# A change to a kernel

A Trainium2 kernel in raw Bass. Each change is traced through the code before it is run; then its result is given, and at the end why.

## The inputs

From the reference program:

~~~python
kernel_name = 'mk_dlrm_tower_d1_rec_r8_fd3d3f'
~~~

The reference program's inputs, by name, type and shape:

~~~text
dense_ctx: float32 [2048, 16]
ids: int32 [2048, 32]
tbl_0: float32 [1000, 64]
tbl_1: float32 [1000, 64]
tbl_2: float32 [1250, 64]
tbl_3: float32 [12500, 64]
tbl_4: float32 [1250, 64]
tbl_5: float32 [125000, 64]
tbl_6: float32 [125000, 64]
tbl_7: float32 [12500, 64]
tbl_8: float32 [12500, 64]
tbl_9: float32 [1250, 64]
tbl_10: float32 [1000, 64]
tbl_11: float32 [1250, 64]
tbl_12: float32 [1250, 64]
tbl_13: float32 [1250, 64]
tbl_14: float32 [12500, 64]
tbl_15: float32 [125000, 64]
tbl_16: float32 [1250, 64]
tbl_17: float32 [1250, 64]
tbl_18: float32 [1250, 64]
tbl_19: float32 [1000, 64]
tbl_20: float32 [1000, 64]
tbl_21: float32 [12500, 64]
tbl_22: float32 [12500, 64]
tbl_23: float32 [1000, 64]
tbl_24: float32 [12500, 64]
tbl_25: float32 [1000, 64]
tbl_26: float32 [1250, 64]
tbl_27: float32 [1250, 64]
tbl_28: float32 [1250, 64]
tbl_29: float32 [1250, 64]
tbl_30: float32 [1250, 64]
tbl_31: float32 [1250, 64]
W_top1: float32 [512, 512]
b_top1: float32 [512]
W_top2: float32 [512, 256]
b_top2: float32 [256]
W_top3: float32 [256, 1]
L0_rec_kernel: float32 [64, 496, 64]
~~~

## The kernel

This version passes the check below.

~~~python
from contextlib import ExitStack
import concourse.bass as bass
from concourse import mybir
F32 = mybir.dt.float32
F32R = mybir.dt.float32r
I32 = mybir.dt.int32
ALU = mybir.AluOpType
ACT = mybir.ActivationFunctionType
P = 128
BATCH, FIELDS, E = 2048, 32, 64
PAIRS = FIELDS * (FIELDS - 1) // 2
DENSE, H1, H2 = 16, 512, 256
CHUNK = 512
CHUNKS = BATCH // CHUNK
SUBS = CHUNK // P
GROUPS = FIELDS // 2
ROW_SLOTS = 4
SPLIT_SLOTS = 4
PROD_SLOTS = 4
STAGE_SLOTS = 3
STAGE_UNITS = 2
AHEAD = 5
DOUBLED_AHEAD = 2
EARLY_FIELDS = 11
KT = H1 // P
OT = H1 // P
HT = H2 // P
SEL_ROWS = 32
LAST_ROWS = SEL_ROWS - DENSE // 4
def plan_units():
    units = []
    for g in range(1, GROUPS):
        if g % 2:
            units.append(("diag", g // 2))
        units += [("full", a, g) for a in range(g)]
    return units
UNITS = plan_units()
NU = len(UNITS)
STAGES = NU // STAGE_UNITS
UNIT_AT = {u: n for n, u in enumerate(UNITS)}
def sum_plan():
    return [(n, x) for n, u in enumerate(UNITS) for x in range(1 if u[0] == "diag" else 2)]
SUMS = sum_plan()
PER_TILE = 4 * SEL_ROWS // 2
def pairs_of(n, x):
    u = UNITS[n]
    if u[0] == "diag":
        return [(4 * u[1], 4 * u[1] + 1), (4 * u[1] + 2, 4 * u[1] + 3)]
    return [(2 * u[1], 2 * u[2] + x), (2 * u[1] + 1, 2 * u[2] + x)]
def last_unit_of(f):
    if f % FIELDS == 0:
        return -1
    return UNIT_AT[("diag", f // 4)] if f % 4 == 1 else UNIT_AT[("full", f // 2 - 1, f // 2)]
def plan_events():
    events, f = [], AHEAD
    for n in range(NU):
        events.append(("unit", n))
        due = last_unit_of(f - SPLIT_SLOTS) + (1 if f > EARLY_FIELDS else 0)
        if f < FIELDS + AHEAD and due <= n and not late_pair(f, n):
            events.append(("prep", f))
            f += 1
    return events + [("prep", f) for f in range(f, FIELDS + AHEAD)]
def late_pair(f, n):
    return f >= FIELDS and n <= UNIT_AT[("full", (f - FIELDS) // 2, GROUPS - 1)] + 1
EVENTS = plan_events()
def plan_sums_at():
    at, issued = [], 0
    for kind, n in EVENTS:
        ready = sum(s[0] <= n - 2 for s in SUMS) if kind == "unit" else 0
        todo = []
        while ready - issued >= 4:
            todo += range(issued, issued + 4)
            issued += 4
        if kind == "unit" and issued < sum(s[0] <= n - PROD_SLOTS + 1 for s in SUMS):
            todo += range(issued, ready)
            issued = ready
        at.append(todo)
    return at, list(range(issued, len(SUMS)))
SUMS_AT, SUMS_LEFT = plan_sums_at()
def stage_target(n):
    return min(STAGES, 6 + 2 * n)
FIRST_STAGES = 6
STAGE_COLS = STAGE_UNITS * 2 * P
GROUP_OF = [2 * u[1] + 1 if u[0] == "diag" else u[2] for u in UNITS]
Z_LOADS = 5
MLP_LOADS = 2 + 4 + (CHUNKS - 1) * Z_LOADS
def tower_kernel(nc, ids, dense_t, k_units, w1, b1, w2, b2, w3, tables, y_out):
    ctx = ExitStack()
    with ctx:
        def sb(name, shape, dt=F32):
            return ctx.enter_context(nc.sbuf_tensor(name, shape, dt))
        def ps(name, shape):
            return ctx.enter_context(nc.psum_tensor(name, shape, F32))
        def sem(name):
            return ctx.enter_context(nc.semaphore(name))
        kw_at = -(-nc.sbuf_base // 32) * 32
        kw = sb("kw", [P, NU * 2 * P], F32R)
        x_pair = sb("x_pair", [P, GROUPS - 1, CHUNK])
        x_diag = sb("x_diag", [P, CHUNK])
        x_high = sb("x_high", [P, SPLIT_SLOTS, CHUNK], F32R)
        x_low = sb("x_low", [P, SPLIT_SLOTS, CHUNK], F32R)
        prod = sb("prod", [P, PROD_SLOTS, 2, CHUNK])
        rows = sb("rows", [P, ROW_SLOTS, SUBS, 2, E])
        k_raw_at = -(-nc.sbuf_base // 32) * 32
        k_raw = sb("k_raw", [P, STAGE_SLOTS, STAGE_UNITS * 2 * P])
        idx = sb("idx", [P, 2, FIELDS // 2 * SUBS], I32)
        ident = sb("ident", [P, P])
        sel = sb("sel", [P, 2 * SEL_ROWS])
        b1_sb = sb("b1_sb", [P, OT])
        b2_sb = sb("b2_sb", [P, HT])
        w3_sb = sb("w3_sb", [P, HT])
        z_out = nc.alloc_sbuf_tensor_at("z_out", [P, CHUNK], F32, offset=k_raw_at)
        taken = [kw_at]
        def over_kw(name, shape):
            t = nc.alloc_sbuf_tensor_at(name, shape, F32, offset=taken[0])
            n = 4
            for d in shape[1:]:
                n *= d
            taken[0] += n
            return t
        z_in = over_kw("z_in", [P, CHUNKS, KT, CHUNK])
        w1_sb = over_kw("w1_sb", [P, KT, H1])
        w2_sb = over_kw("w2_sb", [P, OT, H2])
        units_under_loads = -(-(taken[0] - kw_at) // (2 * P * 4))
        h1_sb = over_kw("h1_sb", [P, OT, CHUNK])
        h2_sb = over_kw("h2_sb", [P, HT, CHUNK])
        y_sb = over_kw("y_sb", [1, BATCH])
        assert taken[0] - kw_at <= NU * 2 * P * 4
        z_dram = nc.dram_tensor("z_scratch", [CHUNKS, KT, P, CHUNK], F32, kind="Internal").ap()
        t_ps = [ps(f"t_ps{i}", [P, 2, CHUNK]) for i in range(2)]
        z_ps = [ps(f"z_ps{i}", [P, CHUNK]) for i in range(2)]
        xt_ps = [ps(f"xt_ps{i}", [P, CHUNK]) for i in range(2)]
        idx_landed = [sem(f"idx_landed{i}") for i in range(2)]
        rows_landed = [sem(f"rows_landed{i}") for i in range(ROW_SLOTS)]
        k_landed = [sem(f"k_landed{i}") for i in range(STAGE_SLOTS)]
        small_landed = sem("small_landed")
        zeros_set = sem("zeros_set")
        ident_set = sem("ident_set")
        sel_zeros_set = sem("sel_zeros_set")
        sel_set = sem("sel_set")
        field_turn = sem("field_turn")
        rows_doubled = sem("rows_doubled")
        xt_ready = sem("xt_ready")
        x_copied = sem("x_copied")
        x_ready = sem("x_ready")
        k_high = sem("k_high")
        k_ready = sem("k_ready")
        t_ready = sem("t_ready")
        prod_ready = sem("prod_ready")
        prod_used = sem("prod_used")
        z_copied = sem("z_copied")
        z_stored = sem("z_stored")
        mlp_landed = sem("mlp_landed")
        z_last_landed = sem("z_last_landed")
        h1_summed = sem("h1_summed")
        h1_ready = sem("h1_ready")
        h2_summed = sem("h2_summed")
        h2_ready = sem("h2_ready")
        y_summed = sem("y_summed")
        y_ready = sem("y_ready")
        y_stored = sem("y_stored")
        block = ctx.enter_context(nc.Block())
        @block.sync
        def _(sp):
            def load_idx(c, half):
                sp.dma_start(idx[:, half, :], ids[c, half]).then_inc(idx_landed[half], 16)
            for half in range(2):
                load_idx(0, half)
            for s in range(STAGES):
                slot = s % STAGE_SLOTS
                if s >= STAGE_SLOTS:
                    sp.wait_ge(k_ready, s - STAGE_SLOTS + 1)
                src = k_units[:, s * STAGE_UNITS * 2 * P:(s + 1) * STAGE_UNITS * 2 * P]
                for half in range(2):
                    sp.dma_start(k_raw[64 * half:64 * half + 64, slot, :], src).then_inc(k_landed[slot], 16)
                if s == 4:
                    sp.dma_start(b1_sb[:, :], b1).then_inc(small_landed, 16)
                    sp.dma_start(b2_sb[:, :], b2).then_inc(small_landed, 16)
                    sp.dma_start(w3_sb[:, :], w3).then_inc(small_landed, 16)
            def store_z(c, k):
                sp.wait_ge(z_copied, c * KT + k + 1)
                sp.dma_start(z_dram[c, k], z_out[:, :]).then_inc(z_stored, 16)
            def next_idx(c, half):
                sp.wait_ge(rows_doubled, c * FIELDS + (half + 1) * (FIELDS // 2))
                load_idx(c + 1, half)
            def load_z(c, landed):
                sp.dma_start(z_in[:, c, 0:KT - 1, :], z_dram[c, 0:KT - 1].rearrange("k p b -> p k b")
                             ).then_inc(landed, 16)
                for q in range(4):
                    own = slice(SEL_ROWS * q, SEL_ROWS * q + LAST_ROWS)
                    sp.dma_start(z_in[own, c, KT - 1, :], z_dram[c, KT - 1, own, :]).then_inc(landed, 16)
            with sp.Fori(0, CHUNKS - 1) as c:
                store_z(c, 0)
                next_idx(c, 0)
                store_z(c, 1)
                store_z(c, 2)
                next_idx(c, 1)
                store_z(c, 3)
            store_z(CHUNKS - 1, 0)
            next_idx(CHUNKS - 1, 0)
            store_z(CHUNKS - 1, 1)
            sp.wait_ge(t_ready, (CHUNKS - 1) * NU + units_under_loads)
            sp.wait_ge(z_stored, (CHUNKS - 1) * KT * 16)
            sp.dma_start(w1_sb[:, :, :], w1).then_inc(mlp_landed, 16)
            sp.dma_start(w2_sb[:, :, :], w2).then_inc(mlp_landed, 16)
            for q in range(4):
                sp.dma_start(z_in[SEL_ROWS * q + LAST_ROWS:SEL_ROWS * (q + 1), :, KT - 1, :],
                             dense_t[q * (DENSE // 4):(q + 1) * (DENSE // 4), :].rearrange("d (c b) -> d c b", c=CHUNKS)
                             ).then_inc(mlp_landed, 16)
            for c in range(CHUNKS - 1):
                load_z(c, mlp_landed)
            store_z(CHUNKS - 1, 2)
            store_z(CHUNKS - 1, 3)
            sp.wait_ge(z_stored, CHUNKS * KT * 16)
            load_z(CHUNKS - 1, z_last_landed)
            sp.wait_ge(y_ready, CHUNKS)
            sp.dma_start(y_out, y_sb[:, :]).then_inc(y_stored, 16)
            sp.wait_ge(y_stored, 16)
        @block.gpsimd
        def _(pool):
            nc.gpsimd.memset(ident[:, :], 0.0).then_inc(zeros_set, 1)
            pool.wait_ge(zeros_set, 1)
            nc.gpsimd.affine_select(out=ident[:, :], in_=ident[:, :], compare_op=ALU.not_equal, fill=1.0,
                                    base=0, pattern=[[-1, P]], channel_multiplier=1).then_inc(ident_set, 1)
            def gather(c, f, first):
                half, at = f // (FIELDS // 2), f % (FIELDS // 2)
                if at == 0:
                    pool.wait_ge(idx_landed[half], c * 16 + 16)
                if not first or f >= ROW_SLOTS:
                    pool.wait_ge(xt_ready, c * FIELDS + f - ROW_SLOTS + 1)
                pool.sem_inc(field_turn, 1)
                for t in range(SUBS):
                    nc.gpsimd.indirect_dma_start(
                        out=rows[:, f % ROW_SLOTS, t, 0, :], out_offset=None, in_=tables[f],
                        in_offset=bass.IndirectOffsetOnAxis(ap=idx[:, half, at * SUBS + t:at * SUBS + t + 1], axis=0),
                    ).then_inc(rows_landed[f % ROW_SLOTS], 16)
            for f in range(FIELDS):
                gather(0, f, True)
            with pool.Fori(1, CHUNKS) as c:
                for f in range(FIELDS):
                    gather(c, f, False)
            for f in range(AHEAD + DOUBLED_AHEAD):
                gather(CHUNKS, f, False)
        @block.scalar
        def _(act):
            def double_rows(c, f):
                gathers = (c * (FIELDS // ROW_SLOTS) + f // ROW_SLOTS + 1) * SUBS
                act.wait_ge(rows_landed[f % ROW_SLOTS], gathers * 16)
                nc.scalar.activation(rows[:, f % ROW_SLOTS, :, 1, :], rows[:, f % ROW_SLOTS, :, 0, :],
                                     ACT.Copy).then_inc(rows_doubled, 1)
            def split_high(s):
                act.wait_ge(k_landed[s % STAGE_SLOTS], 32 * (s // STAGE_SLOTS + 1))
                nc.scalar.activation(kw[:, s * STAGE_COLS:(s + 1) * STAGE_COLS], k_raw[:, s % STAGE_SLOTS, :],
                                     ACT.Copy).then_inc(k_high, 1)
            def copy_field(c, f):
                act.wait_ge(xt_ready, c * FIELDS + f + 1)
                xt, g = xt_ps[f % 2], f % FIELDS // 2
                if f % 4 == 2:
                    if f >= AHEAD:
                        act.wait_ge(prod_ready, c * NU + UNIT_AT[("diag", f // 4 - 1)] + 1)
                    act.wait_ge(x_copied, c * FIELDS + f - 1)
                    nc.scalar.activation(x_diag[0:64, :], x_pair[0:64, g - 1, :], ACT.Copy)
                    nc.scalar.activation(x_diag[64:128, :], xt[64:128, :], ACT.Copy)
                side = slice(64, 128) if f % 2 else slice(0, 64)
                if f >= FIELDS:
                    act.wait_ge(prod_ready, c * NU + UNIT_AT[("full", g, GROUPS - 1)] + 1)
                if f % FIELDS == 0:
                    nc.scalar.activation(x_pair[side, g, :], xt[side, :], ACT.Copy).then_inc(x_copied, 1)
                    return
                if g < GROUPS - 1:
                    nc.scalar.activation(x_pair[side, g, :], xt[side, :], ACT.Copy)
                if f >= AHEAD and (f - SPLIT_SLOTS) % FIELDS:
                    act.wait_ge(t_ready, c * NU + last_unit_of(f - SPLIT_SLOTS) + 1)
                nc.scalar.activation(x_high[:, f % SPLIT_SLOTS, :], xt[:, :], ACT.Copy).then_inc(x_copied, 1)
            def copy_z(c, k, first):
                last_sum = min((k + 1) * PER_TILE, len(SUMS)) - 1
                act.wait_ge(prod_used, c * NU + SUMS[last_sum][0] + 1)
                if first and k == 0:
                    act.wait_ge(k_ready, STAGES)
                if not first or k >= 1:
                    act.wait_ge(z_stored, (c * KT + k) * 16)
                nc.scalar.activation(z_out[:, :], z_ps[k % 2][:, :], ACT.Copy).then_inc(z_copied, 1)
            def chunk(c, first):
                staged, issued, copied = FIRST_STAGES, 0, 0
                for todo, (kind, n) in zip(SUMS_AT, EVENTS):
                    if kind == "unit":
                        while first and staged < stage_target(n):
                            split_high(staged)
                            staged += 1
                    else:
                        copy_field(c, n)
                        double_rows(c, n + DOUBLED_AHEAD)
                    if copied < (issued - 1) // PER_TILE:
                        copy_z(c, copied, first)
                        copied += 1
                    issued += len(todo)
                for k in range(copied, KT):
                    copy_z(c, k, first)
            for f in range(DOUBLED_AHEAD):
                double_rows(0, f)
            for s in range(FIRST_STAGES):
                split_high(s)
            for f in range(AHEAD):
                copy_field(0, f)
                double_rows(0, f + DOUBLED_AHEAD)
            chunk(0, True)
            with act.Fori(1, CHUNKS) as c:
                chunk(c, False)
            def relu_1(n, first):
                for o in range(OT):
                    act.wait_ge(h1_summed, n * OT + o + 1)
                    if not first and o == 0:
                        act.wait_ge(h2_summed, n * HT)
                    nc.scalar.activation(h1_sb[:, o, :], t_ps[o // 2][:, o % 2, :], ACT.Relu,
                                         bias=b1_sb[:, o:o + 1]).then_inc(h1_ready, 1)
            def relu_2(n, first):
                for o in range(HT):
                    act.wait_ge(h2_summed, n * HT + o + 1)
                    if not first and o == 0:
                        act.wait_ge(y_summed, n)
                    nc.scalar.activation(h2_sb[:, o, :], z_ps[o][:, :], ACT.Relu,
                                         bias=b2_sb[:, o:o + 1]).then_inc(h2_ready, 1)
            act.wait_ge(small_landed, 48)
            relu_1(0, True)
            relu_2(0, True)
            with act.Fori(1, CHUNKS - 1) as n:
                relu_1(n, False)
                relu_2(n, False)
            relu_1(CHUNKS - 1, False)
            relu_2(CHUNKS - 1, False)
        @block.vector
        def _(dve):
            def split_low(s):
                cols = slice(s * STAGE_COLS, (s + 1) * STAGE_COLS)
                dve.wait_ge(k_high, s + 1)
                nc.vector.tensor_tensor(kw[64:128, cols], k_raw[64:128, s % STAGE_SLOTS, :],
                                        kw[64:128, cols].bitcast(F32), ALU.subtract).then_inc(k_ready, 1)
            def low_part(c, f):
                dve.wait_ge(x_copied, c * FIELDS + f + 1)
                if f % FIELDS == 0:
                    dve.sem_inc(x_ready, 1)
                    return
                slot = f % SPLIT_SLOTS
                nc.vector.tensor_tensor(x_low[:, slot, :], xt_ps[f % 2][:, :], x_high[:, slot, :].bitcast(F32),
                                        ALU.subtract).then_inc(x_ready, 1)
            def multiply(c, n, first):
                dve.wait_ge(t_ready, c * NU + n + 1)
                if not first or n >= PROD_SLOTS:
                    dve.wait_ge(prod_used, c * NU + n - PROD_SLOTS + 1)
                if UNITS[n][0] == "diag":
                    nc.vector.tensor_tensor(prod[:, n % PROD_SLOTS, 0, :], t_ps[n % 2][:, 0, :], x_diag[:, :],
                                            ALU.mult).then_inc(prod_ready, 1)
                else:
                    x_i = x_pair[:, UNITS[n][1]:UNITS[n][1] + 1, :].to_broadcast([P, 2, CHUNK])
                    nc.vector.tensor_tensor(prod[:, n % PROD_SLOTS, :, :], t_ps[n % 2][:, :, :], x_i,
                                            ALU.mult).then_inc(prod_ready, 1)
            def chunk(c, first):
                staged = FIRST_STAGES
                for kind, n in EVENTS:
                    if kind == "unit":
                        while first and staged < stage_target(n):
                            split_low(staged)
                            staged += 1
                        multiply(c, n, first)
                    else:
                        low_part(c, n)
            nc.vector.memset(sel[:, :], 0.0).then_inc(sel_zeros_set, 1)
            dve.wait_ge(sel_zeros_set, 1)
            nc.vector.memset(sel[0:64, SEL_ROWS - 2:SEL_ROWS - 1], 1.0).then_inc(sel_set, 1)
            nc.vector.memset(sel[64:128, SEL_ROWS - 1:SEL_ROWS], 1.0).then_inc(sel_set, 1)
            for s in range(FIRST_STAGES):
                split_low(s)
            for f in range(AHEAD):
                low_part(0, f)
            chunk(0, True)
            with dve.Fori(1, CHUNKS) as c:
                chunk(c, False)
            with dve.Fori(0, CHUNKS) as n:
                dve.wait_ge(y_summed, n + 1)
                nc.vector.tensor_copy(y_sb[0:1, bass.ds(n * CHUNK, CHUNK)], xt_ps[0][0:1, :]).then_inc(y_ready, 1)
        @block.tensor
        def _(pe):
            def transpose(c, f, first):
                pe.wait_ge(rows_doubled, c * FIELDS + f + 1)
                if not first or f >= 2:
                    pe.wait_ge(x_ready, c * FIELDS + f - 1)
                for t in range(SUBS):
                    last = nc.tensor.transpose(xt_ps[f % 2][:, t * P:(t + 1) * P],
                                               rows[:, f % ROW_SLOTS, t, :, :].rearrange("p a e -> p (a e)"),
                                               ident[:, :])
                last.then_inc(xt_ready, 1)
            def contract(c, n, first):
                u = UNITS[n]
                if not first or n >= 2:
                    pe.wait_ge(prod_ready, c * NU + n - 1)
                if n == 0 or GROUP_OF[n] != GROUP_OF[n - 1]:
                    pe.wait_ge(x_ready, c * FIELDS + 2 * GROUP_OF[n] + 2)
                if first and n % STAGE_UNITS == 0:
                    pe.wait_ge(k_ready, n // STAGE_UNITS + 1)
                for x in range(2):
                    k_part = kw[:, (2 * n + x) * P:(2 * n + x + 1) * P]
                    diag = u[0] == "diag"
                    out = t_ps[n % 2][:, 0 if diag else x, :]
                    slot = (4 * u[1] + 1 + 2 * x if diag else 2 * u[2] + x) % SPLIT_SLOTS
                    nc.tensor.matmul(out, k_part, x_high[:, slot, :], start=not (diag and x), stop=False)
                    last = nc.tensor.matmul(out, k_part, x_low[:, slot, :], start=False, stop=not (diag and not x))
                last.then_inc(t_ready, 1)
            def sum_over_e(c, m, first):
                n, x = SUMS[m]
                k, q, r = m // PER_TILE, m % 4, m % PER_TILE // 4
                if m % PER_TILE == 0 and not (first and k < 2):
                    pe.wait_ge(z_copied, c * KT + k - 1)
                if x == 0:
                    pe.wait_ge(prod_ready, c * NU + n + 1)
                mm = nc.tensor.matmul(z_ps[k % 2][SEL_ROWS * q:SEL_ROWS * (q + 1), :],
                                      sel[:, SEL_ROWS - 2 - 2 * r:2 * SEL_ROWS - 2 - 2 * r], prod[:, n % PROD_SLOTS, x, :],
                                      start=r == 0, stop=m + 4 >= len(SUMS) or r == PER_TILE // 4 - 1)
                if m == len(SUMS) - 1 or SUMS[m + 1][0] != n:
                    mm.then_inc(prod_used, 1)
            def chunk(c, first):
                for todo, (kind, n) in zip(SUMS_AT, EVENTS):
                    if kind == "unit":
                        contract(c, n, first)
                    else:
                        transpose(c, n, first)
                    for m in todo:
                        sum_over_e(c, m, first)
                for m in SUMS_LEFT:
                    sum_over_e(c, m, first)
            pe.wait_ge(ident_set, 1)
            pe.wait_ge(sel_set, 2)
            for f in range(AHEAD):
                transpose(0, f, True)
            chunk(0, True)
            with pe.Fori(1, CHUNKS) as c:
                chunk(c, False)
            def layer_1(n, first):
                for o in range(OT):
                    if not first:
                        pe.wait_ge(h1_ready, (n - 1) * OT + o + 1)
                    for k in range(KT):
                        last = nc.tensor.matmul(t_ps[o // 2][:, o % 2, :], w1_sb[:, k, o * P:(o + 1) * P],
                                                z_in[:, n, k, :], start=k == 0, stop=k == KT - 1)
                    last.then_inc(h1_summed, 1)
            def layer_2(n, first):
                pe.wait_ge(h1_ready, (n + 1) * OT)
                for o in range(HT):
                    if not first:
                        pe.wait_ge(h2_ready, (n - 1) * HT + o + 1)
                    for k in range(OT):
                        last = nc.tensor.matmul(z_ps[o][:, :], w2_sb[:, k, o * P:(o + 1) * P], h1_sb[:, k, :],
                                                start=k == 0, stop=k == OT - 1)
                    last.then_inc(h2_summed, 1)
            def layer_3(n, first):
                pe.wait_ge(h2_ready, (n + 1) * HT)
                if not first:
                    pe.wait_ge(y_ready, n)
                for k in range(HT):
                    last = nc.tensor.matmul(xt_ps[0][0:1, :], w3_sb[:, k:k + 1], h2_sb[:, k, :],
                                            start=k == 0, stop=k == HT - 1)
                last.then_inc(y_summed, 1)
            pe.wait_ge(mlp_landed, 16 * MLP_LOADS)
            pe.wait_ge(z_copied, CHUNKS * KT)
            pe.wait_ge(x_ready, CHUNKS * FIELDS + AHEAD)
            pe.wait_ge(small_landed, 48)
            layer_1(0, True)
            layer_1(1, False)
            layer_2(0, True)
            layer_3(0, True)
            with pe.Fori(2, CHUNKS - 1) as n:
                layer_1(n, False)
                layer_2(n - 1, False)
                layer_3(n - 1, False)
            pe.wait_ge(z_last_landed, 16 * Z_LOADS)
            layer_1(CHUNKS - 1, False)
            for n in range(CHUNKS - 2, CHUNKS):
                layer_2(n, False)
                layer_3(n, False)
def kernel(**inputs):
    import numpy as np
    import concourse.bacc as bacc
    from concourse.bass_utils import run_bass_kernel_spmd
    ids = np.asarray(inputs["ids"])
    by_chunk = ids.reshape(CHUNKS, SUBS, P, 2, FIELDS // 2).transpose(0, 3, 2, 4, 1)
    by_chunk = by_chunk.reshape(CHUNKS, 2, P, FIELDS // 2 * SUBS)
    by_chunk = np.concatenate([by_chunk, by_chunk[:1]], axis=0)
    pair_at = {}
    for n, (i, j) in enumerate(zip(*np.triu_indices(FIELDS, k=1))):
        pair_at[int(i), int(j)] = n
    k = np.asarray(inputs["L0_rec_kernel"])
    k_units = np.zeros((E, NU, 2, 2, E), k.dtype)
    for n, u in enumerate(UNITS):
        if u[0] == "diag":
            for x, pair in enumerate(pairs_of(n, 0)):
                k_units[:, n, x, x] = k[:, pair_at[pair]]
        else:
            for x in range(2):
                for y, pair in enumerate(pairs_of(n, x)):
                    k_units[:, n, x, y] = k[:, pair_at[pair]]
    w1 = np.asarray(inputs["W_top1"])
    order = np.zeros((KT, 4, SEL_ROWS), np.int64)
    for m, (n, x) in enumerate(SUMS):
        for y, pair in enumerate(pairs_of(n, x)):
            order[m // PER_TILE, m % 4, 2 * (m % PER_TILE // 4) + y] = pair_at[pair]
    order[KT - 1, :, LAST_ROWS:] = PAIRS + np.arange(DENSE).reshape(4, DENSE // 4)
    def tiles(a, n):
        return np.ascontiguousarray(a.reshape(n, P, -1).transpose(1, 0, 2))
    arrays = {
        "ids": by_chunk,
        "dense_t": np.asarray(inputs["dense_ctx"]).T,
        "k_units": k_units.reshape(E, NU * 2 * P),
        "w1": tiles(w1[order.reshape(-1)], KT),
        "b1": np.asarray(inputs["b_top1"]).reshape(OT, P).T,
        "w2": tiles(np.asarray(inputs["W_top2"]), OT),
        "b2": np.asarray(inputs["b_top2"]).reshape(HT, P).T,
        "w3": np.asarray(inputs["W_top3"]).reshape(HT, P).T,
    }
    arrays |= {f"tbl_{f}": np.asarray(inputs[f"tbl_{f}"]) for f in range(FIELDS)}
    arrays = {name: np.ascontiguousarray(a) for name, a in arrays.items()}
    nc = bacc.Bacc("TRN2", target_bir_lowering=False, num_devices=1)
    ap = {name: nc.dram_tensor(f"{name}_dram", a.shape, mybir.dt.from_np(a.dtype), kind="ExternalInput").ap()
          for name, a in arrays.items()}
    y = nc.dram_tensor("y_dram", (1, BATCH), F32, kind="ExternalOutput").ap()
    tower_kernel(nc, ap["ids"], ap["dense_t"], ap["k_units"], ap["w1"], ap["b1"], ap["w2"], ap["b2"], ap["w3"],
                 [ap[f"tbl_{f}"] for f in range(FIELDS)], y)
    r = run_bass_kernel_spmd(nc, [{f"{name}_dram": a for name, a in arrays.items()}], core_ids=[0])
    return r.results[0]["y_dram"].reshape(BATCH, 1)
~~~

## The check

Each version is built for the chip and then run in the instruction-level simulator with its race detector on. The run must end, and the outputs must be finite and agree with the reference within bounds. A version can fail by a data race, a semaphore race, a deadlock, NaN or inf, wrong values, a read of memory that it has not written, or a refusal by the build. The simulator fills memory that was never written with NaN and refuses most reads of bytes that still belong to an earlier tile.

## Change 1, to the kernel above

~~~diff
--- before.py
+++ after.py
@@ -14,14 +14,16 @@
 CHUNKS = BATCH // CHUNK
 SUBS = CHUNK // P
 GROUPS = FIELDS // 2
-ROW_SLOTS = 4
+ROW_SLOTS = 8
+TWICE_SLOTS = 2
 SPLIT_SLOTS = 4
 PROD_SLOTS = 4
-STAGE_SLOTS = 3
-STAGE_UNITS = 2
+STAGE_SLOTS = 2
 AHEAD = 5
 DOUBLED_AHEAD = 2
-EARLY_FIELDS = 11
+EARLY_FIELDS = 10
+DELAY = 2
+FIRST_STAGES = 6
 KT = H1 // P
 OT = H1 // P
 HT = H2 // P
@@ -36,7 +38,11 @@
     return units
 UNITS = plan_units()
 NU = len(UNITS)
-STAGES = NU // STAGE_UNITS
+UNIT_COLS = [3 * E if u[0] == "diag" else 4 * E for u in UNITS]
+COL_OF = [sum(UNIT_COLS[:n]) for n in range(NU)]
+KW_COLS = sum(UNIT_COLS)
+STAGE_COLS = 8 * E
+STAGES = -(-KW_COLS // STAGE_COLS)
 UNIT_AT = {u: n for n, u in enumerate(UNITS)}
 def sum_plan():
     return [(n, x) for n, u in enumerate(UNITS) for x in range(1 if u[0] == "diag" else 2)]
@@ -52,17 +58,32 @@
         return -1
     return UNIT_AT[("diag", f // 4)] if f % 4 == 1 else UNIT_AT[("full", f // 2 - 1, f // 2)]
 def plan_events():
-    events, f = [], AHEAD
+    after = {}
+    for f in range(AHEAD, FIELDS + AHEAD):
+        free = last_unit_of(f - SPLIT_SLOTS)
+        g = f // 2 - 1
+        if f < EARLY_FIELDS:
+            at = free
+        elif f < FIELDS:
+            at = UNIT_AT[("full", 0, g)] + (1 if f % 2 == 0 else g // 2)
+        elif f < FIELDS + 2:
+            at = UNIT_AT[("full", 0, GROUPS - 1)] + (3 if f % 2 == 0 else 7)
+        else:
+            at = NU - 1
+        after.setdefault(at, []).append(f)
+    events = []
     for n in range(NU):
-        events.append(("unit", n))
-        due = last_unit_of(f - SPLIT_SLOTS) + (1 if f > EARLY_FIELDS else 0)
-        if f < FIELDS + AHEAD and due <= n and not late_pair(f, n):
-            events.append(("prep", f))
-            f += 1
-    return events + [("prep", f) for f in range(f, FIELDS + AHEAD)]
-def late_pair(f, n):
-    return f >= FIELDS and n <= UNIT_AT[("full", (f - FIELDS) // 2, GROUPS - 1)] + 1
+        events += [("unit", n)] + [("prep", f) for f in after.get(n, [])]
+    return events
 EVENTS = plan_events()
+def plan_vector_events():
+    events = [e for e in EVENTS if e[0] == "unit"]
+    for f in reversed(range(AHEAD, FIELDS + AHEAD)):
+        at = [e for e in EVENTS[:EVENTS.index(("prep", f))] if e[0] == "unit"][-1][1]
+        delay = DELAY if EARLY_FIELDS <= f < FIELDS + 2 else 0
+        events.insert(events.index(("unit", min(at + delay, NU - 1))) + 1, ("prep", f))
+    return events
+VECTOR_EVENTS = plan_vector_events()
 def plan_sums_at():
     at, issued = [], 0
     for kind, n in EVENTS:
@@ -77,10 +98,10 @@
         at.append(todo)
     return at, list(range(issued, len(SUMS)))
 SUMS_AT, SUMS_LEFT = plan_sums_at()
+def stages_of(n):
+    return -(-(COL_OF[n] + UNIT_COLS[n]) // STAGE_COLS)
 def stage_target(n):
-    return min(STAGES, 6 + 2 * n)
-FIRST_STAGES = 6
-STAGE_COLS = STAGE_UNITS * 2 * P
+    return min(STAGES, FIRST_STAGES + n)
 GROUP_OF = [2 * u[1] + 1 if u[0] == "diag" else u[2] for u in UNITS]
 Z_LOADS = 5
 MLP_LOADS = 2 + 4 + (CHUNKS - 1) * Z_LOADS
@@ -94,15 +115,16 @@
         def sem(name):
             return ctx.enter_context(nc.semaphore(name))
         kw_at = -(-nc.sbuf_base // 32) * 32
-        kw = sb("kw", [P, NU * 2 * P], F32R)
+        kw = sb("kw", [P, KW_COLS], F32R)
         x_pair = sb("x_pair", [P, GROUPS - 1, CHUNK])
         x_diag = sb("x_diag", [P, CHUNK])
         x_high = sb("x_high", [P, SPLIT_SLOTS, CHUNK], F32R)
         x_low = sb("x_low", [P, SPLIT_SLOTS, CHUNK], F32R)
         prod = sb("prod", [P, PROD_SLOTS, 2, CHUNK])
-        rows = sb("rows", [P, ROW_SLOTS, SUBS, 2, E])
+        rows = sb("rows", [P, ROW_SLOTS, SUBS, E])
+        rows_twice = sb("rows_twice", [P, TWICE_SLOTS, SUBS, 2, E])
         k_raw_at = -(-nc.sbuf_base // 32) * 32
-        k_raw = sb("k_raw", [P, STAGE_SLOTS, STAGE_UNITS * 2 * P])
+        k_raw = sb("k_raw", [P, STAGE_SLOTS, STAGE_COLS])
         idx = sb("idx", [P, 2, FIELDS // 2 * SUBS], I32)
         ident = sb("ident", [P, P])
         sel = sb("sel", [P, 2 * SEL_ROWS])
@@ -121,11 +143,11 @@
         z_in = over_kw("z_in", [P, CHUNKS, KT, CHUNK])
         w1_sb = over_kw("w1_sb", [P, KT, H1])
         w2_sb = over_kw("w2_sb", [P, OT, H2])
-        units_under_loads = -(-(taken[0] - kw_at) // (2 * P * 4))
+        units_under_loads = sum(4 * col < taken[0] - kw_at for col in COL_OF)
         h1_sb = over_kw("h1_sb", [P, OT, CHUNK])
         h2_sb = over_kw("h2_sb", [P, HT, CHUNK])
         y_sb = over_kw("y_sb", [1, BATCH])
-        assert taken[0] - kw_at <= NU * 2 * P * 4
+        assert taken[0] - kw_at <= KW_COLS * 4
         z_dram = nc.dram_tensor("z_scratch", [CHUNKS, KT, P, CHUNK], F32, kind="Internal").ap()
         t_ps = [ps(f"t_ps{i}", [P, 2, CHUNK]) for i in range(2)]
         z_ps = [ps(f"z_ps{i}", [P, CHUNK]) for i in range(2)]
@@ -170,9 +192,9 @@
                 slot = s % STAGE_SLOTS
                 if s >= STAGE_SLOTS:
                     sp.wait_ge(k_ready, s - STAGE_SLOTS + 1)
-                src = k_units[:, s * STAGE_UNITS * 2 * P:(s + 1) * STAGE_UNITS * 2 * P]
+                lo, hi = s * STAGE_COLS, min((s + 1) * STAGE_COLS, KW_COLS)
                 for half in range(2):
-                    sp.dma_start(k_raw[64 * half:64 * half + 64, slot, :], src).then_inc(k_landed[slot], 16)
+                    sp.dma_start(k_raw[64 * half:64 * half + 64, slot, 0:hi - lo], k_units[:, lo:hi]).then_inc(k_landed[slot], 16)
                 if s == 4:
                     sp.dma_start(b1_sb[:, :], b1).then_inc(small_landed, 16)
                     sp.dma_start(b2_sb[:, :], b2).then_inc(small_landed, 16)
@@ -227,11 +249,11 @@
                 if at == 0:
                     pool.wait_ge(idx_landed[half], c * 16 + 16)
                 if not first or f >= ROW_SLOTS:
-                    pool.wait_ge(xt_ready, c * FIELDS + f - ROW_SLOTS + 1)
+                    pool.wait_ge(rows_doubled, c * FIELDS + f - ROW_SLOTS + 1)
                 pool.sem_inc(field_turn, 1)
                 for t in range(SUBS):
                     nc.gpsimd.indirect_dma_start(
-                        out=rows[:, f % ROW_SLOTS, t, 0, :], out_offset=None, in_=tables[f],
+                        out=rows[:, f % ROW_SLOTS, t, :], out_offset=None, in_=tables[f],
                         in_offset=bass.IndirectOffsetOnAxis(ap=idx[:, half, at * SUBS + t:at * SUBS + t + 1], axis=0),
                     ).then_inc(rows_landed[f % ROW_SLOTS], 16)
             for f in range(FIELDS):
@@ -246,12 +268,13 @@
             def double_rows(c, f):
                 gathers = (c * (FIELDS // ROW_SLOTS) + f // ROW_SLOTS + 1) * SUBS
                 act.wait_ge(rows_landed[f % ROW_SLOTS], gathers * 16)
-                nc.scalar.activation(rows[:, f % ROW_SLOTS, :, 1, :], rows[:, f % ROW_SLOTS, :, 0, :],
+                nc.scalar.activation(rows_twice[:, f % TWICE_SLOTS, :, :, :],
+                                     rows[:, f % ROW_SLOTS, :, None, :].to_broadcast([P, SUBS, 2, E]),
                                      ACT.Copy).then_inc(rows_doubled, 1)
             def split_high(s):
                 act.wait_ge(k_landed[s % STAGE_SLOTS], 32 * (s // STAGE_SLOTS + 1))
-                nc.scalar.activation(kw[:, s * STAGE_COLS:(s + 1) * STAGE_COLS], k_raw[:, s % STAGE_SLOTS, :],
-                                     ACT.Copy).then_inc(k_high, 1)
+                lo, hi = s * STAGE_COLS, min((s + 1) * STAGE_COLS, KW_COLS)
+                nc.scalar.activation(kw[:, lo:hi], k_raw[:, s % STAGE_SLOTS, 0:hi - lo], ACT.Copy).then_inc(k_high, 1)
             def copy_field(c, f):
                 act.wait_ge(xt_ready, c * FIELDS + f + 1)
                 xt, g = xt_ps[f % 2], f % FIELDS // 2
@@ -331,10 +354,10 @@
         @block.vector
         def _(dve):
             def split_low(s):
-                cols = slice(s * STAGE_COLS, (s + 1) * STAGE_COLS)
+                lo, hi = s * STAGE_COLS, min((s + 1) * STAGE_COLS, KW_COLS)
                 dve.wait_ge(k_high, s + 1)
-                nc.vector.tensor_tensor(kw[64:128, cols], k_raw[64:128, s % STAGE_SLOTS, :],
-                                        kw[64:128, cols].bitcast(F32), ALU.subtract).then_inc(k_ready, 1)
+                nc.vector.tensor_tensor(kw[64:128, lo:hi], k_raw[64:128, s % STAGE_SLOTS, 0:hi - lo],
+                                        kw[64:128, lo:hi].bitcast(F32), ALU.subtract).then_inc(k_ready, 1)
             def low_part(c, f):
                 dve.wait_ge(x_copied, c * FIELDS + f + 1)
                 if f % FIELDS == 0:
@@ -356,7 +379,7 @@
                                             ALU.mult).then_inc(prod_ready, 1)
             def chunk(c, first):
                 staged = FIRST_STAGES
-                for kind, n in EVENTS:
+                for kind, n in VECTOR_EVENTS:
                     if kind == "unit":
                         while first and staged < stage_target(n):
                             split_low(staged)
@@ -386,7 +409,7 @@
                     pe.wait_ge(x_ready, c * FIELDS + f - 1)
                 for t in range(SUBS):
                     last = nc.tensor.transpose(xt_ps[f % 2][:, t * P:(t + 1) * P],
-                                               rows[:, f % ROW_SLOTS, t, :, :].rearrange("p a e -> p (a e)"),
+                                               rows_twice[:, f % TWICE_SLOTS, t, :, :].rearrange("p a e -> p (a e)"),
                                                ident[:, :])
                 last.then_inc(xt_ready, 1)
             def contract(c, n, first):
@@ -395,11 +418,12 @@
                     pe.wait_ge(prod_ready, c * NU + n - 1)
                 if n == 0 or GROUP_OF[n] != GROUP_OF[n - 1]:
                     pe.wait_ge(x_ready, c * FIELDS + 2 * GROUP_OF[n] + 2)
-                if first and n % STAGE_UNITS == 0:
-                    pe.wait_ge(k_ready, n // STAGE_UNITS + 1)
+                if first:
+                    pe.wait_ge(k_ready, stages_of(n))
                 for x in range(2):
-                    k_part = kw[:, (2 * n + x) * P:(2 * n + x + 1) * P]
                     diag = u[0] == "diag"
+                    at = COL_OF[n] + (E if diag else P) * x
+                    k_part = kw[:, at:at + P]
                     out = t_ps[n % 2][:, 0 if diag else x, :]
                     slot = (4 * u[1] + 1 + 2 * x if diag else 2 * u[2] + x) % SPLIT_SLOTS
                     nc.tensor.matmul(out, k_part, x_high[:, slot, :], start=not (diag and x), stop=False)
@@ -488,15 +512,13 @@
     for n, (i, j) in enumerate(zip(*np.triu_indices(FIELDS, k=1))):
         pair_at[int(i), int(j)] = n
     k = np.asarray(inputs["L0_rec_kernel"])
-    k_units = np.zeros((E, NU, 2, 2, E), k.dtype)
+    parts, zeros = [], np.zeros((E, E), k.dtype)
     for n, u in enumerate(UNITS):
         if u[0] == "diag":
-            for x, pair in enumerate(pairs_of(n, 0)):
-                k_units[:, n, x, x] = k[:, pair_at[pair]]
+            first, second = (k[:, pair_at[pair]] for pair in pairs_of(n, 0))
+            parts += [first, zeros, second]
         else:
-            for x in range(2):
-                for y, pair in enumerate(pairs_of(n, x)):
-                    k_units[:, n, x, y] = k[:, pair_at[pair]]
+            parts += [k[:, pair_at[pair]] for x in range(2) for pair in pairs_of(n, x)]
     w1 = np.asarray(inputs["W_top1"])
     order = np.zeros((KT, 4, SEL_ROWS), np.int64)
     for m, (n, x) in enumerate(SUMS):
@@ -508,7 +530,7 @@
     arrays = {
         "ids": by_chunk,
         "dense_t": np.asarray(inputs["dense_ctx"]).T,
-        "k_units": k_units.reshape(E, NU * 2 * P),
+        "k_units": np.concatenate(parts, axis=1),
         "w1": tiles(w1[order.reshape(-1)], KT),
         "b1": np.asarray(inputs["b_top1"]).reshape(OT, P).T,
         "w2": tiles(np.asarray(inputs["W_top2"]), OT),
~~~

### Trace

1. The diff, in order.
 - Constants: `ROW_SLOTS` 8, new `TWICE_SLOTS` 2, `STAGE_SLOTS` 2, `EARLY_FIELDS` 10, new `DELAY` 2.
 - Packed `kw` columns: `UNIT_COLS`, `COL_OF`, `KW_COLS`, `STAGES`.
 - `plan_events` places each prep at a fixed unit. `VECTOR_EVENTS` shifts the `low_part` calls on the Vector queue.
 - `stages_of` is new, and `stage_target` grows by 1 per unit.
 - Buffers: `kw`, `rows`, new `rows_twice`, `k_raw`; `units_under_loads` is recounted.
 - Sync loads, `split_high` and `split_low` use `lo:hi`.
 - Gathers wait on `rows_doubled`; `double_rows` broadcasts into `rows_twice`; the transpose reads `rows_twice`.
 - `contract` waits `k_ready` per unit and uses overlapping diag columns.
 - The host builds `parts`.

2. Unit numbering. g=1: diag 0 = 0, full(0,1) = 1. g=2: 2, 3. g=3: diag 4, fulls 5-7. g=4: 8-11. g=5: diag 12, fulls 13-17. g=6: 18-23. g=7: diag 24, fulls 25-31. The last group, g=15, has diag 112 and fulls 113-127. NU is 128 with 8 diags. KW_COLS = 8*192 + 120*256 = 32256, and 32256/512 = 63 whole stages, so no tail is partial.

3. Space per partition. `kw` goes from 131072 to 129024 (-2048), `rows` stays 8192, `rows_twice` adds 4096, and `k_raw` goes from 6144 to 4096 (-2048). The net is 0 bytes. `z_out` needs 2048 bytes at `k_raw_at` and stays inside `k_raw`. The overlay is 45056 + 8192 + 4096 + 8192 = 65536 bytes, below 129024, so the assert holds.

4. Rows path. Could a gather overwrite a slot still being read? `rows` is now read only by `double_rows`, and gather f waits `rows_doubled >= f-7`, which is completion of field f-8 in the same slot. The landed count for f=8 is (0+1+1)*4 = 8 gathers, which matches slot 0. For f=32 it is 5*4 = 20, the same as c=1, f=0. The reuse is covered.

5. `rows_twice` with two slots. `double_rows(f+2)` overwrites the slot of transpose f. It is issued after `copy_field(f)`, whose first line is `act.wait_ge(xt_ready, c * FIELDS + f + 1)`, so that transpose has completed. Transpose f waits `rows_doubled` f+1. The ScalarE source is an SBUF read with a zero step in a free dimension and partitions in dim 0, so the operand form fits.

6. Kernel stages. Does `k_raw` with two slots lock up? Load s=2 waits `k_ready` 1. ScalarE does `split_high(0)`, and VectorE's prologue begins with `split_low(0)`, so the load proceeds. In the chunk, stage 6 is split at unit 1 and its load needs `k_ready` 5, supplied by the prologue. Unit 12 ends at column 3*192+10*256 = 3136, so `stages_of(12)` = 7, while 18 stages are scheduled before `multiply(12)`. Each unit's columns are split in time.

7. Diag columns. x=0 reads [first, zeros] at COL, and x=1 reads [zeros, second] at COL+64, ending at 192. The host order `[first, zeros, second]` agrees, and values are preserved.

8. New prep positions: f=5 after unit 0, 6 and 7 after 1, 8 after 3, 9 after 4. For f=10, g=4, giving 8+1 = 9. For f=11, g = 11//2-1 = 4, giving 8+4//2 = 10. For f=12, 13+1 = 14; for f=13, 13+2 = 15. Are the split slots free? f=11 needs `last_unit_of(7)` = 7, and f=13 needs `last_unit_of(9)` = 12. Both positions are later, so TensorE and ScalarE have workable orders by themselves.

9. Now the Vector order. `delay = DELAY if EARLY_FIELDS <= f < FIELDS + 2 else 0` gives 2 for f=10 and f=11. Field 10 goes from unit 9 to after unit 11. Field 11 goes from unit 10 to after unit 12, since the insert is at `events.index(("unit", 12)) + 1`. Is that too late for the group that uses field 11?

10. Unit 12 is diag 2, with GROUP_OF = 5, while unit 11 is group 4. TensorE therefore executes `pe.wait_ge(x_ready, c * FIELDS + 2 * GROUP_OF[n] + 2)`, which is `x_ready >= 12` at c=0. Only `low_part` increments `x_ready`, once per field. Fields 0-4 come from the prologue and 5-10 by unit 11, making 11. The twelfth increment is `low_part(0, 11)`.

11. VectorE issues `multiply(0, 12)` before `low_part(0, 11)`. That multiply starts with `dve.wait_ge(t_ready, c * NU + n + 1)`, which is 13. `t_ready` is incremented only by `contract`, and its thirteenth increment is that of unit 12. So TensorE waits for `x_ready` 12, VectorE waits for `t_ready` 13, and each increment lies behind the other's wait on an in-order queue. The cycle is independent of timing.

12. Could anything before it release the cycle? The sequencer-only `dve.sem_inc(x_ready, 1)` applies at field 0 and again at field 32, far behind the stopped wait. Nothing adds to `x_ready` between `low_part(0, 10)` and the stopped wait. ScalarE does copy field 11, since transpose 11 needs only `x_ready` 10, but that raises `x_copied` only.

13. Other fields. f=13 moves to after 17 and is needed at 18. f=15 moves from 21 to 23 and is needed at 24. f=17 moves from 28 to 30 and is needed at 32. f=31 moves from 105 to 107 and is needed at 112. f=9 has no delay and lands at 4, before 8. Field 11 alone crosses its group's start.

14. Faults ahead of unit 12 in the first chunk: x_diag for f=10 waits `prod_ready` 5, past diag 1 (unit 4). Transpose 10 waits `x_ready` 9 and transpose 11 waits 10, so the reused `xt_ps` banks have been drained by `low_part(8)` and `low_part(9)`. No earlier race is found.

15. Weighing. The rows, stage and column changes hold up on the printed lines. The delayed `low_part(11)` makes a certain circular wait between VectorE and TensorE at unit 12 of the first chunk. The forecast is a hang, with everything downstream waiting as well.

Verdict before the run: it deadlocks (chance of passing: 3 in 100).

### Result

The version deadlocked.

~~~text
DeadlockException: Deadlock detected!
simulate(): machine quiescent with 16 timeline(s) still parked — deadlock:
  core 0 I-123: parked on SemWait { wait: SyncWait { sync_type: semaphore, id: 123, ant_name: Some("k_ready"), wait_mode: sem_ge_imm, wait_value: Some(19), wait_reg: None }, receive_overhead_ns: 0 }
  core 0 I-1551: parked on SemWait { wait: SyncWait { sync_type: semaphore, id: 119, ant_name: Some("xt_ready"), wait_mode: sem_ge_imm, wait_value: Some(13), wait_reg: None }, receive_overhead_ns: 8 }
  core 0 I-2392: parked on SemWait { wait: SyncWait { sync_type: semaphore, id: 124, ant_name: Some("t_ready"), wait_mode: sem_ge_imm, wait_value: Some(13), wait_reg: None }, receive_overhead_ns: 11 }
  core 0 I-3861: parked on SemWait { wait: SyncWait { sync_type: semaphore, id: 121, ant_name: Some("x_ready"), wait_mode: sem_ge_imm, wait_value: Some(12), wait_reg: None }, receive_overhead_ns: 12 }
[cut]
~~~

## Trying a fix

Steps 9 to 11 found it: `x_ready` 12 and `t_ready` 13 face each other at unit 12, so the delay line needs a cap. A second cycle lies behind it: `copy_z(0, 0)` awaits `k_ready` 63 before `FIRST_STAGES + n` lets ScalarE issue every `split_high`.

~~~diff
--- before.py
+++ after.py
@@ -81,5 +81,5 @@
     for f in reversed(range(AHEAD, FIELDS + AHEAD)):
         at = [e for e in EVENTS[:EVENTS.index(("prep", f))] if e[0] == "unit"][-1][1]
-        delay = DELAY if EARLY_FIELDS <= f < FIELDS + 2 else 0
+        delay = min(DELAY, last_unit_of(f - f % 2 - 2) - at) if EARLY_FIELDS <= f < FIELDS + 2 else 0
         events.insert(events.index(("unit", min(at + delay, NU - 1))) + 1, ("prep", f))
     return events
@@ -102,5 +102,5 @@
     return -(-(COL_OF[n] + UNIT_COLS[n]) // STAGE_COLS)
 def stage_target(n):
-    return min(STAGES, FIRST_STAGES + n)
+    return min(STAGES, FIRST_STAGES + 2 * n)
 GROUP_OF = [2 * u[1] + 1 if u[0] == "diag" else u[2] for u in UNITS]
 Z_LOADS = 5
~~~

Field 11 moves to after unit 11; the other delays stay. The first `copy_z` needs 65 issued sums, near unit 37, when the old pace has split about 43 of 63 stages. The doubled pace ends at unit 29. With two slots, its last load at unit n needs `split_low(3 + 2 * n)`, which VectorE reaches at unit n - 1, so no cycle appears. The space total is unchanged. An unseen race in the later chunks is the remaining risk. Chance of passing: 88 in 100.

The patched version passed the check.

The run confirms the two edits together, not on a chip; the pace edit was not tested alone, and its cycle rests on the count. By that count the first `copy_z` comes at unit 38, with 44 stages split. The patch cures both faults. It gives up one unit of field 11's delay, and the change's one stage per unit, hence part of the spread of the splits over later units. The printed lines show no further place to mend.

## Why change 1 failed

Each engine issues in program order, so an increment that another engine needs before a unit must stand ahead of the first wait that this unit alone can release. Before the change both queues followed `EVENTS`, with field 11 after unit 8, well ahead of group 5.

The second rule has the same source. `z_out` lies over `k_raw`, so `copy_z` with `k == 0` in the first chunk waits for all `STAGES`, and every `split_high` must stand ahead of it on ScalarE's queue. The sums issued reach 64 at unit 35 and 68 at unit 37, so the copy is placed at unit 38. At `FIRST_STAGES + n` the last split comes at unit 57, behind that wait, and VectorE cannot supply the missing `k_ready` increments without it. Before the change `6 + 2 * n` finished the 64 stages at unit 29.

A chip would hang too, since no schedule releases these waits; not run.

The trace in hindsight. Steps 9 to 11 decided the first fault, and their counts hold. Step 6 followed the stages only as far as unit 12 and left out the `k_ready` wait in `copy_z`, so step 15's claim that the stage changes "hold up on the printed lines" is false: by the count, the slower pace makes a second cycle. One side remark is false too. Step 6 says "VectorE's prologue begins with `split_low(0)`"; it begins with `nc.vector.memset(sel[:, :], 0.0)`, a wait and two more memsets, which leaves the conclusion on the early loads intact. Step 8's closing words on ScalarE hold for the places of the preps only: the order of `copy_z(0, 0)` and the last `split_high` calls on its queue was not workable. The parked `xt_ready` 13 confirms step 12: ScalarE got past field 11. The parked `k_ready` 19 agrees with step 6's 18 stages before `multiply(12)`. The run of the patched version reports no fault in the rows, `rows_twice` and packed-column changes that steps 4, 5 and 7 closed.

To carry over. When one engine's copy of a shared event list is delayed, check for each delayed increment that it still precedes that engine's wait on the first work another engine holds back for it; test the smallest groups, where a fixed delay is most likely to cross the group's start. When a pace is slowed, look for a wait on the whole count further down the same queue.
